# A change to a kernel

A Trainium2 kernel in raw Bass. Each change is traced through the code before it is run; then its result is given, and at the end why.

## The inputs

From the reference program:

~~~python
kernel_name = 'mk_decoder_postln_d2_seqx_r8_7ba2c5'
~~~

The reference program's inputs, by name, type and shape:

~~~text
x: float32 [4, 256, 128]
ctx_512: float32 [4, 1601, 64]
L0_attn_Wq: float32 [128, 128]
L0_attn_bq: float32 [128]
L0_attn_Wk: float32 [128, 128]
L0_attn_bk: float32 [128]
L0_attn_Wv: float32 [128, 128]
L0_attn_bv: float32 [128]
L0_attn_Wo: float32 [128, 128]
L0_attn_bo: float32 [128]
L0_xattn_Wk: float32 [128, 128]
L0_xattn_bk: float32 [128]
L0_xattn_Wq: float32 [128, 128]
L0_xattn_bq: float32 [128]
L0_xattn_Wv: float32 [128, 128]
L0_xattn_bv: float32 [128]
L0_xattn_Wck: float32 [64, 128]
L0_xattn_bck: float32 [128]
L0_xattn_Wcq: float32 [128, 128]
L0_xattn_bcq: float32 [128]
L0_xattn_Wcv: float32 [64, 128]
L0_xattn_bcv: float32 [128]
L0_xattn_Wp: float32 [128, 128]
L0_xattn_bp: float32 [128]
L0_ffn_Wg: float32 [8, 128]
L0_ffn_W1: float32 [8, 256, 128]
L0_ffn_b1: float32 [8, 256]
L0_ffn_W2: float32 [8, 256, 128]
L0_ffn_b2: float32 [8, 256]
L0_ffn_W3: float32 [8, 128, 256]
L0_ffn_b3: float32 [8, 128]
L1_attn_w_in: float32 [128, 256]
L1_attn_b_in: float32 [256]
L1_attn_w_gx: float32 [8, 32, 16]
L1_attn_b_gx: float32 [128]
L1_attn_w_ga: float32 [8, 32, 16]
L1_attn_b_ga: float32 [128]
L1_attn_a_real_param: float32 [128]
L1_attn_a_imag_param: float32 [128]
L1_attn_w_out: float32 [256, 128]
L1_attn_b_out: float32 [128]
L1_xattn_Wq: float32 [128, 128]
L1_xattn_bq: float32 [128]
L1_xattn_Wk: float32 [64, 128]
L1_xattn_bk: float32 [128]
L1_xattn_Wv: float32 [64, 128]
L1_xattn_bv: float32 [128]
L1_ffn_w1_w: float32 [512, 128]
L1_ffn_w1_s: float32 [512]
L1_ffn_w2_w: float32 [512, 128]
L1_ffn_w2_s: float32 [512]
L1_ffn_h1_w: float32 [512, 512]
L1_ffn_h1_s: float32 [512]
L1_ffn_h2_w: float32 [512, 512]
L1_ffn_h2_s: float32 [512]
L1_ffn_w3_w: float32 [128, 512]
L1_ffn_w3_s: float32 [128]
~~~

## The kernel

This version passes the check below. Parts that the changes do not touch are left out, as marked.

~~~python
from contextlib import ExitStack
import numpy as np
import concourse.bass as bass
from concourse import mybir
ALU = mybir.AluOpType
ACT = mybir.ActivationFunctionType
AX = mybir.AxisListType
F32 = mybir.dt.float32
BF16 = mybir.dt.bfloat16
F32R = mybir.dt.float32r
U32 = mybir.dt.uint32
NB, TQ, C = 4, 256, 128
T = NB * TQ
H, HD = 16, 8
TK, CC = 1601, 64
# ... lines 16 to 20 left out
ROWS = 6 * HD
KROWS = ROWS + 2
GROUP = 64
VW = HD + 1
E, DFF = 8, 256
HID = 512
CH = 512
NCH = T // CH
# ... lines 29 to 32 left out
PART_AT = (1, 2, 0)
KPART = (0, 0, 0, 1, 1, 2)
# ... lines 35 to 41 left out
EXP_LN = "natural_log_exp_and_others"
# ... lines 43 to 45 left out
def columns_of(tensor, widths):
    at, views = 0, []
# ... lines 48 to 51 left out
def decoder_program(nc, a, out):
    persistent = ExitStack()
    with persistent:
        def keep(name, shape, dt=F32):
            return persistent.enter_context(nc.sbuf_tensor(name, shape, dt))
# ... lines 57 to 59 left out
        def sems(stack, *names):
            made = [sem_owner[0].enter_context(nc.semaphore(n)) for n in names]
            if sem_owner[0] is first_sems:
                first_named.extend(made)
            return made
        X = keep("X", [C, T])
        R = keep("R", [C, T])
        base = keep("base", [128, a["base"].shape[1]])
        mean_out, averager, ident, biases = columns_of(base, [C, C, 128, len(BIAS_COLUMNS)])
        ctx_t = keep("ctx_t", [128, NB, TK])
        col = {n: biases[:, i:i + 1] for i, n in enumerate(BIAS_COLUMNS)}
        kc_scr = nc.dram_tensor("kc_scr", [NB, 64, 6, 2, TK], BF16).ap()
        xs_scr = {n: nc.dram_tensor(f"{n}_scr", [NB, 64, 6, 2, TQ], BF16).ap() for n in ("ks", "qs", "qc")}
        exp_scr = nc.dram_tensor("exp_scr", [E, 2, 128, 3 * DFF], F32).ap()
# ... lines 74 to 106 stand in the diff
            parts = pe, pe2, act, act2, dve, x_ready
            return (*parts, act_log, act_exp) if apart else parts
        b3 = keep("b3", [E, C])
        later = {n: keep(f"w_{n}", a[n].shape) for n in ("wg", "iota")}
        slots_scope = ExitStack()
        persistent.enter_context(slots_scope)
        def slot(name, shape, dt):
            return slots_scope.enter_context(nc.sbuf_tensor(name, shape, dt))
# ... lines 115 to 121 left out
        def held(scope, name, shape, dt=F32):
            return scope.enter_context(nc.sbuf_tensor(name, shape, dt))
        later.update({n: held(outputs_scope, f"w_{n}", a[n].shape) for n in ("spread", "wp", "wp_all")})
        later["ident"] = ident
        DEN = 4 * 2 * TQ // 128
# ... lines 127 to 139 left out
        with ExitStack() as st:
# ... lines 141 to 156 left out
            s1 = ps[:, 4:8, :].rearrange("p (n e) k -> p n e k", e=2)
# ... lines 158 to 234 left out
            pe_ln, pe_ln2, act_ln, act_ln2, dve_ln, x_ready = ln_parts(st, "ln1", by_chunk[:, :, 0], by_chunk[:, :, 1], g_r,
                                                                       buffers=(qsq, *ln1_buffers))
# ... lines 237 to 255 left out
            with nc.Block() as block:
                @block.sync
                def _(sp):
# ... lines 259 to 264 left out
                    def split_out(kind, b):
# ... lines 266 to 268 left out
                        for part, ready in enumerate(((j_hi, j + 1), (j_mid, j + 1), lows(j))):
                            sp.wait_ge(*ready)
                            for r in range(6):
                                if rows[r] == part:
                                    src = xk[:, part, q] if kind == "ks" else xq[:, PART_AT[part], ("qc", "qs").index(kind), q]
# ... lines 274 to 281 left out
                    def load_split(kind, m):
# ... lines 283 to 285 left out
                        for e in range(2):
                            row = 16 * g + HD * e
                            dst = ks[s][head_rows(e)] if kind == "ks" else qq[s][head_rows(e), ("qc", "qs").index(kind)]
                            src = xs_scr[kind][b, row:row + HD].rearrange("c r j t -> (c r) (j t)")
                            sp.dma_start(dst, src).then_inc(slot_in[s] if kind == "qc" else self_in[s], 16)
                    def max_rows(m):
                        s = m % SLOTS
                        sp.wait_ge(mrow_ready, m + 1)
                        for e in range(2):
                            for part in range(2):
                                at = GROUP * e + ROWS + part
                                sp.dma_start(qq[s][at:at + 1, :, :, :].rearrange("o k j (t q) -> o (k j t) q", t=2),
                                             mrow[s][8 * e:8 * e + 8, part, :]).then_inc(max_in[s], 16)
                    for c in range(NCH):
                        at = slice(c * CH, (c + 1) * CH)
# ... lines 301 to 339 left out
                def _(pool):
# ... lines 341 to 350 left out
                    def parts_out(b):
# ... lines 352 to 355 left out
                        for r in range(6):
                            src = (hi, mid, low)[KPART[r]]
# ... lines 358 to 386 left out
                    def split_slab(i):
# ... lines 388 to 390 left out
                        whole = min(w, TK - c0)
# ... lines 392 to 976 left out
        def right(name, shape, dt=F32):
# ... lines 978 to 981 left out
        up_in, down_in = ([persistent.enter_context(nc.semaphore(f"{n}_in{s}")) for s in range(2)] for n in ("up", "down"))
# ... lines 983 to 985 left out
def emit_rest(nc, a, out, keep, sems, first_sems, first_named, ln_parts, X, R, ctx_t, col, scopes, later, experts, b3,
# ... lines 987 to 989 left out
    def load_up(sp, e, s):
        for part in range(2):
            src = parts_of_all[part, bass.ds(e, 1), :, 0:2 * DFF].rearrange("o p n -> (o p) n")
            sp.dma_start(up_w[s][part][:].bitcast(F32), src).then_inc(up_in[s], 16)
        sp.dma_start(exp_bias[s][:], a["wexp"][bass.ds(e, 1), :, 3 * DFF:].rearrange("o p n -> (o p) n")).then_inc(up_in[s], 16)
    def load_down(sp, e, s):
        for part in range(2):
            src = parts_of_all[part, bass.ds(e, 1), :, 2 * DFF:].rearrange("o p n -> (o p) n")
# ... lines 998 to 1002 left out
    NM = HID // 128
# ... lines 1004 to 1006 left out
    with ExitStack() as st:
        def sb(name, shape, dt=F32):
            return st.enter_context(nc.sbuf_tensor(name, shape, dt))
# ... lines 1010 to 1013 left out
        w12 = sb("w12", [128, 8, 4])
# ... lines 1015 to 1019 left out
        NF = DFF // 128
        comb_bc = [sb(f"comb_bc{s}", [128, T]) for s in range(2)]
        sg = sb("sg", [128, 2, CH])
        hv = sb("hv", [128, 2, CH])
        whole = sb("whole4", [128, 4, CH])
        hh = [sb(f"hh_{part}", [128, 4, CH], F32R) for part in ("high", "low")]
        xa = [sb(f"x4_{part}", [C, T], F32R) for part in ("high", "low")]
        ln_buffers = [sb(f"ln_{n}", [C, T]) for n in ("sq", "ln", "rstd")]
        ps = st.enter_context(nc.psum_tensor("ps4", [128, 8, 512], F32))
        (r_kept, gates, chain, expd, combs, comb_ps, comb_sb, first_ps, stored) = sems(
            st, "r_kept", "gates", "b3_chain", "expd", "combs", "comb_ps", "comb_sb", "first_ps", "stored")
        comb_in = sems(st, "comb_in0", "comb_in1")
        (x_high, x_low, full_done, high_done, later_in, gv_ready, sg_done, hv_done, h_done, w3_done, out_done, r_ready) = sems(
            st, "b4_x_high", "b4_x_low", "b4_full", "b4_high", "b4_later", "gv_ready", "sg_done", "hv_done", "h_done", "w3_done", "moe_out", "b4_r")
        pe_ln2_c, pe_ln2_v, act_ln2_c, act_ln2_v, dve_ln2, x2_ready = ln_parts(
            st, "ln2", ps[:, 4:6, :], ps[:, 6:8, :], r_kept, buffers=ln_buffers, first=1)
        pe_ln, pe_ln2, act_ln, act_ln2, dve_ln, x_ready = ln_parts(
# ... lines 1037 to 1039 left out
        tiles = [(f, c) for f in range(NF) for c in range(NCH)]
        NT = len(tiles)
        with nc.Block() as block:
# ... lines 1043 to 1074 left out
            def _(pe):
# ... lines 1076 to 1099 left out
                def passes(o, weight, x, start):
                    pe.matmul(o, weight[0], x[0], start=start, stop=False, skip_group_check=True)
                    pe.matmul(o, weight[0], x[1], start=False, stop=False, skip_group_check=True)
                    return pe.matmul(o, weight[1], x[0], start=False, stop=True, skip_group_check=True)
                def up(i, s, k):
                    f, c = tiles[k]
                    done = i * (2 * NT) + (s * NT + k + 1)
                    pe.wait_ge(sg_done, done)
                    pe.wait_ge(hv_done, done)
                    for m in range(2):
                        at = m * DFF + f * 128
                        last = passes(ps[:, 2 * m + k % 2, :], [w[:, at:at + 128] for w in up_w[s]],
                                      [x[:, c * CH:(c + 1) * CH] for x in xa], True)
                    last.then_inc(gv_ready, 1)
# ... lines 1114 to 1151 left out
            def _(act):
                act.sem_inc(sg_done, GV_FREE)
                def x_part(c):
                    at = slice(c * CH, (c + 1) * CH)
# ... lines 1156 to 1164 left out
                def gate(i, s, k):
# ... lines 1166 to 1168 left out
                    act.activation(sg[:, k % 2, :], ps[:, k % 2, :], ACT.Silu,
                                   bias=exp_bias[s][:, f:f + 1]).then_inc(sg_done, 1)
# ... lines 1171 to 1195 left out
            def _(dve):
                dve.sem_inc(r_kept, NCH)
                dve.sem_inc(hv_done, GV_FREE)
                def x_part(c):
                    at = slice(c * CH, (c + 1) * CH)
# ... lines 1201 to 1241 left out
                def gated(i, s, k):
                    f, c = tiles[k]
                    dve.wait_ge(sg_done, i * (2 * NT) + (GV_FREE + s * NT + k + 1))
                    dve.scalar_tensor_tensor(out=hv[:, k % 2, :], in0=ps[:, 2 + k % 2, :],
                                             scalar=exp_bias[s][:, NF + f:NF + f + 1],
                                             in1=sg[:, k % 2, :], op0=ALU.add, op1=ALU.mult).then_inc(hv_done, 1)
# ... lines 1248 to 1284 left out
                for c in range(NCH):
                    dve.tensor_tensor(R[:, c * CH:(c + 1) * CH], ps[:, 4 + c, :], X[:, c * CH:(c + 1) * CH],
                                      ALU.add).then_inc(r_ready, 1)
# ... lines 1288 to 1290 left out
    with ExitStack() as st:
        def sb(name, shape, dt=F32):
            return st.enter_context(nc.sbuf_tensor(name, shape, dt))
# ... lines 1294 to 1305 left out
        high_w, low_w = ({n: sb(f"{part}_{n}", a[n].shape, F32R) for n in FFN_WEIGHTS} for part in ("high", "low"))
        with ExitStack() as whole_scope:
            ffn_w = {n: whole_scope.enter_context(nc.sbuf_tensor(f"w_{n}", a[n].shape, F32))[:] for n in ("w12", "w3")}
        hidden_parts = [sb(f"hidden{i}", [128, NM, CH], F32R) for i in range(3)]
        ln_buffers = [sb(f"ln456_{n}", [C, T]) for n in ("sq", "ln", "rstd")]
# ... lines 1311 to 1315 left out
        ps = st.enter_context(nc.psum_tensor("ps5", [128, 8, 512], F32))
        s1, s2, o_ps, fin = ps[:, 0:4, :], ps[:, 4:6, :], ps[:, 6, :], ps[:, 7, :]
# ... lines 1318 to 1321 left out
        pe_ln4, pe_ln4_v, act_ln4, act_ln4_v, dve_ln4, x4_ready = ln_parts(st, "ln4", ps[:, 6:8, :], ps[:, 0:2, :], r4_ready,
                                                                           buffers=ln_buffers)
# ... lines 1324 to 1330 left out
        nm = sb("nm6", [128, 2 * NB])
        nm_b = sb("nm_b6", [128, 2 * NB])
        rden, att = (later["carry"][:, i * 2 * TQ:(i + 1) * 2 * TQ].rearrange("p (s q) -> p s q", s=2) for i in range(2))
        (q_ps, q_sb, qk_ps, qk_sb, s1_ready, s1_red, row_ps, row_sb, s2_ready, exp_done, av_done, o_sb, fin_ps,
# ... lines 1335 to 1341 stand in the diff
        MAJOR_AT = {b: (2, 3) if b == 0 else (0, 2) for b in range(NB - 1)}
        xa = [[up_w[c][part] for c in range(NCH)] for part in range(2)]
        place = [[over_context(ctx_2, n, F32R) for n in range(2)], hidden_parts[1:],
                 [hidden_parts[0], qk[:].rearrange("p i n -> p (i n)").rearrange("p (m n) -> p m n", m=NM)]]
        def by_512(weight):
            whole = weight.rearrange("p i n -> p (i n)")
            return [whole[:, i * 512:(i + 1) * 512] for i in range(whole.shape[1] // 512)]
        order = ("h1w", "w12", "w3", "h2w")
        whole_w = {**in_context, **ffn_w}
# ... lines 1351 to 1375 stand in the diff
                for n in ffn_w:
                    pool.dma_start(ffn_w[n], a[n]).then_inc(ffn_in, 16)
                pool.wait_ge(ffn_in, 16 * len(ffn_w))
                for k, (c, m) in enumerate(tiles):
                    pool.wait_ge(high_done, k + 1)
                    pool.tensor_tensor(ha[c][1][:, m, :], whole[:, k % 4, :], ha[c][0][:, m, :],
                                       ALU.subtract).then_inc(ha_done, 1)
            @block.tensor
            def _(pe):
                for c in range(NCH):
                    for i in range(2):
                        pe.matmul(ps[:, 2 * c + i, :], win[:, i, :], X[:, c * CH:(c + 1) * CH],
                                  start=True, stop=True).then_inc(xh, 1)
                for c in range(NCH):
                    pe.wait_ge(xh_sb, 2 * c + 2)
                    for i in range(2):
                        for half, x in enumerate(("xre", "xim")):
# ... lines 1393 to 1401 left out
                pe.matmul(ps[:, 0, C:C + 1], wk[:], col["bq6"], start=True, stop=True).then_inc(qk_w_ps, 1)
# ... lines 1403 to 1409 left out
                def query_products(c, bank):
                    pe.wait_ge(x4_ready, c + 1)
                    pe.matmul(ps[:, bank, :], qk_w[:, 0:C], X[:, c * CH:(c + 1) * CH], start=True, stop=True).then_inc(qk_ps, 1)
# ... lines 1413 to 1418 left out
                def queries(c, bank):
                    pe.matmul(ps[:, bank, :], wq[:], X[:, c * CH:(c + 1) * CH], start=True, stop=True).then_inc(q_ps, 1)
# ... lines 1421 to 1432 left out
                def max_row(b):
                    pe.wait_ge(nm_done, b + 1)
                    if b >= 2:
                        pe.wait_ge(att_done, b - 1)
                    if b == 1:
                        pe.wait_ge(bkq_sb, NCH)
# ... lines 1439 to 1445 left out
                def scores_t(b, p):
                    k = b * PAIRS + p
                    pe.wait_ge(filled, k + 1)
                    at = slice(b * TQ, (b + 1) * TQ)
# ... lines 1450 to 1456 left out
                def outputs(b, p):
                    k = b * PAIRS + p
                    pe.wait_ge(exp_done, k + 1)
                    for t in range(2 * p, min(2 * p + 2, NKT)):
                        m = 128 if t < NKT - 1 else KLAST
                        side = slice(CC * (t % 2), CC * (t % 2 + 1))
# ... lines 1463 to 1465 left out
                def passes(o, weight, m, x, first, last):
                    high, low = (w[:, m * 128:(m + 1) * 128] for w in weight)
                    pe.matmul(o, high, x[0], start=first, stop=False)
                    pe.matmul(o, high, x[1], start=False, stop=False)
                    return pe.matmul(o, low, x[0], start=False, stop=last)
                def up(k):
                    c, m = tiles[k]
# ... lines 1473 to 1484 stand in the diff
                pe.wait_ge(chain[0], INPUTS + 1)
                keep_clock(8)
                state_products(0, range(4))
                keep_clock(2)
# ... lines 1489 to 1507 left out
                for b in range(NB):
                    for p in range(PAIRS):
                        if p + 1 < PAIRS:
# ... lines 1511 to 1517 left out
                        if b == 0 and p == 3:
                            pe.wait_ge(qk_sb, NCH)
                            queries(1, 7)
                        if b == 0 and p == 4:
                            bias_products(1, 7)
                        if b + 1 < NB and p in MAJOR_AT[b]:
                            query_major(b + 1, MAJOR_AT[b].index(p))
# ... lines 1525 to 1534 stand in the diff
                        scores_t(b + 1, 0)
                    if b == NB - 1:
                        up(0)
                    pe.wait_ge(o_sb, b + 1)
                    if b:
                        pe.wait_ge(att_done, b)
                    pe.matmul(fin[:, 0:TQ], wv[:], osb[:, b % 2, :], start=True, stop=True)
                    pe.wait_ge(added, (PAIRS - 1) * (b + 1))
# ... lines 1543 to 1576 stand in the diff
                act.activation(sp_[:, 0:1], col["a_real"], ACT.Abs).then_inc(act_chain, 1)
                act.wait_ge(act_chain, 1)
                act.activation(sp_[:, 1:2], sp_[:, 0:1], ACT.Exp, scale=-1.0).then_inc(act_chain, 1)
                act.wait_ge(act_chain, 2)
                act.activation(sp_[:, 2:3], sp_[:, 1:2], ACT.Ln, bias=col["one"]).then_inc(spc, 1)
                for c in range(NCH):
                    for i, (dst, b) in enumerate((("xre", "b_in0"), ("xim", "b_in1"))):
                        act.wait_ge(xh, 2 * c + i + 1)
                        act.activation(v[dst][:, c * CH:(c + 1) * CH], ps[:, 2 * c + i, :], ACT.Identity,
                                       bias=col[b]).then_inc(xh_sb, 1)
                for c in range(NCH):
                    for i, (dst, b) in enumerate((("gx", "bgx"), ("ga", "bga"))):
                        act.wait_ge(gate_ps, 2 * c + i + 1)
                        act.activation(v[dst][:, c * CH:(c + 1) * CH], ps[:, 4 + 2 * c + i, :], ACT.Sigmoid,
                                       bias=col[b]).then_inc(gate_sb, 1)
                act.preload_act_table_set(EXP_LN)
                act.wait_ge(spd, 1)
                for c in range(NCH):
                    s = slice(c * CH, (c + 1) * CH)
                    act.wait_ge(gate_sb, 2 * c + 2)
                    act.activation(v["nrm"][:, s], v["ga"][:, s], ACT.Exp, scale=sp_[:, 6:7]).then_inc(mags, 1)
                    act.activation(v["mag"][:, s], v["ga"][:, s], ACT.Exp, scale=sp_[:, 5:6]).then_inc(mags, 1)
# ... lines 1599 to 1603 left out
                for c in range(NCH):
# ... lines 1605 to 1607 left out
                    act.activation(v["s"][:, s], v["tau"][:, s], ACT.Sin, scale=PI).then_inc(trig, 1)
                    act.wait_ge(act_chain, 2 * c + 3)
                    act.activation(v["c"][:, s], v["tk"][:, s], ACT.Sin, scale=-PI, bias=col["half_pi"]).then_inc(trig, 1)
                    act.wait_ge(trig, 3 * c + 1)
                    act.activation(v["sq"][:, s], v["s"][:, s], ACT.Square).then_inc(act_chain, 1)
                    act.wait_ge(act_chain, 2 * c + 4)
                    act.activation(v["cs"][:, s], v["sq"][:, s], ACT.Identity, scale=-2.0, bias=col["one"]).then_inc(trig, 1)
# ... lines 1615 to 1619 left out
                def queries(c, bank):
                    act.wait_ge(q_ps, c + 1)
                    act.activation(q[:, c * CH:(c + 1) * CH], ps[:, bank, :], ACT.Identity, bias=col["bq6"]).then_inc(q_sb, 1)
                queries(0, 5)
                def weight_high_part(i):
                    if i == LOADED:
                        act.wait_ge(ffn_in, 16 * len(ffn_w))
                    act.activation(pieces[i][1], pieces[i][0], ACT.Copy).then_inc(weight_high, 1)
                def shifts(k):
# ... lines 1629 to 1631 left out
                    if k < 2:
                        act.wait_ge(*((qk_sb, 1), (r4_ready, NCH))[k])
# ... lines 1634 to 1639 left out
                for b in range(NB):
                    for p in range(PAIRS):
                        k = b * PAIRS + p
                        act.wait_ge(s2_ready, k + 1)
                        if k >= RING:
                            act.wait_ge(av_done, k - RING + 1)
                            before, step = divmod(k - RING, PAIRS)
                            act.wait_ge(added, (PAIRS - 1) * before + max(step, 1))
                        m, w = (128, 2 * TQ) if p < PAIRS - 1 or NKT % 2 == 0 else (KLAST, TQ)
                        act.activation(prob[0:m, k % RING].rearrange("p i q -> p (i q)")[:, 0:w], s2[0:m, k % 2, 0:w],
                                       ACT.Exp).then_inc(exp_done, 1)
                        if p < PAIRS - 2:
                            shifts(k + 2)
                        for i in HIGH_AT.get((b, p), ()):
                            weight_high_part(i)
                        if b == 0 and p == 0:
                            act_ln4(1)
                        if b == 0 and p == 1:
# ... lines 1658 to 1666 stand in the diff
                            shifts((b + 1) * PAIRS + p)
                act.preload_act_table(ACT.Silu)
                for k, (c, m) in enumerate(tiles):
# ... lines 1670 to 1703 stand in the diff
                dve.tensor_scalar(sp_[:, 3:4], col["a_real"], 0.0, None, ALU.max).then_inc(spe, 1)
                dve.wait_ge(spe, 1)
                dve.tensor_tensor(sp_[:, 4:5], sp_[:, 3:4], sp_[:, 2:3], ALU.add).then_inc(spe, 1)
                dve.wait_ge(spe, 2)
                dve.tensor_scalar(sp_[:, 5:6], sp_[:, 4:5], -8.0, None, ALU.mult)
                dve.tensor_scalar(sp_[:, 6:7], sp_[:, 4:5], -16.0, None, ALU.mult).then_inc(spd, 1)
                count = [0] * NCH
# ... lines 1711 to 1740 left out
                def norms(c):
# ... lines 1742 to 1744 left out
                    dve.tensor_scalar(w["t2"], w["nrm"], -1.0, 1.0, ALU.mult, ALU.add).then_inc(nrm_in, 1)
# ... lines 1746 to 1793 left out
                def output(c):
                    dve.wait_ge(states_ps, c + 1)
                    dve.scalar_tensor_tensor(out=R[:, c * CH:(c + 1) * CH], in0=ps[:, 4 + c, :], scalar=col["b_out"],
                                             in1=X[:, c * CH:(c + 1) * CH], op0=ALU.add, op1=ALU.add).then_inc(r4_ready, 1)
                def split_x(c):
                    at = slice(c * CH, (c + 1) * CH)
                    dve.wait_ge(x5_ready, c + 1)
                    dve.tensor_copy(xa[0][c][:], X[:, at]).then_inc(x_split, 1)
                    dve.wait_ge(x_split, 2 * c + 1)
                    dve.tensor_tensor(xa[1][c][:], X[:, at], xa[0][c][:], ALU.subtract).then_inc(x_split, 1)
                def split_qk(c, bank):
                    at = slice(c * CH, (c + 1) * CH)
                    dve.wait_ge(qk_ps, c + 1)
                    dve.tensor_scalar(qk_high[:, at], ps[:, bank, :], qk_w[:, C:C + 1], None, ALU.add).then_inc(qk_part, 1)
                    dve.wait_ge(qk_part, c + 1)
                    dve.scalar_tensor_tensor(out=qk_low[:, at], in0=ps[:, bank, :], scalar=qk_w[:, C:C + 1], in1=qk_high[:, at],
                                             op0=ALU.add, op1=ALU.subtract).then_inc(qk_sb, 1)
                def add(b, p):
                    k = b * PAIRS + p
                    dve.wait_ge(exp_done, k + 1)
                    if p == 1:
                        if b >= 2:
                            dve.wait_ge(fin_ps, b - 1)
                        dve.tensor_tensor(total[:, b % 2], prob[:, (k - 1) % RING], prob[:, k % RING], ALU.add).then_inc(added, 1)
                    elif p:
                        dve.wait_ge(added, (PAIRS - 1) * b + p - 1)
                        rows, sides = (slice(0, 128), slice(0, 2)) if p < PAIRS - 1 else (slice(0, KLAST), slice(0, 1))
                        dve.tensor_tensor(total[rows, b % 2, sides], total[rows, b % 2, sides], prob[rows, k % RING, sides],
                                          ALU.add).then_inc(added, 1)
                def bias_part(c, bank):
                    dve.wait_ge(bkq_ps, c + 1)
                    dve.tensor_copy(bkq[:, NB * c:NB * (c + 1)], ps[:, bank, BKQ_AT:BKQ_AT + NB]).then_inc(bkq_sb, 1)
                def maxima(b, tiles):
                    for t in tiles:
# ... lines 1828 to 1831 left out
                        dve.tensor_reduce(nm[:, n:n + 1], s1[:].rearrange("p b n -> p (b n)")[:, 0:TK], AX.X, ALU.max,
                                          negate=True).then_inc(s1_red, 1)
                    if t:
                        dve.wait_ge(bkq_sb, 1 + b // (NB // NCH))
                        dve.wait_ge(s1_red, n + 1)
                        dve.tensor_tensor(nm_b[:, n - 1:n + 1], nm[:, n - 1:n + 1], bkq[:, n - 1:n + 1],
                                          ALU.subtract).then_inc(nm_done, 1)
                def weight_low_part(i):
                    dve.wait_ge(weight_high, i + 1)
                    dve.tensor_tensor(pieces[i][2], pieces[i][0], pieces[i][1], ALU.subtract).then_inc(split, 1)
# ... lines 1842 to 1847 stand in the diff
                phases(1)
                inputs(0)
                states(0)
                turned_back(0)
# ... lines 1852 to 1856 left out
                turned_back(1, first=False)
                row(0)
                output(1)
                for b in range(NB):
                    for p in range(PAIRS):
                        if b + 1 < NB and p == PAIRS - 1:
                            row(b + 1)
                        add(b, p)
                        for i in LOW_AT.get((b, p), ()):
                            weight_low_part(i)
                        if b == 0 and p == 1:
                            dve_ln4(1)
                        if b == 0 and p == 2:
                            split_qk(1, 7)
                        if b == 0 and p == 4:
# ... lines 1872 to 1882 stand in the diff
                    dve.tensor_tensor(att[:, b % 2, :], fin[:, 0:TQ], rden[:, b % 2, :], ALU.mult).then_inc(att_done, 1)
                    dve.wait_ge(att_done, b + 1)
                    s = slice(b * TQ, (b + 1) * TQ)
                    last = dve.scalar_tensor_tensor(out=R[:, s], in0=att[:, b % 2, :], scalar=col["bv6"], in1=X[:, s],
# ... lines 1887 to 1904 stand in the diff
                        if m == 0 and place_read[c]:
                            dve.wait_ge(*place_read[c])
                        high, low = (part[:, m, :] for part in dst[c])
                        dve.tensor_copy(high, whole[:, k % 4, :]).then_inc(high_done, 1)
                        dve.wait_ge(high_done, base_count + k + 1)
# ... lines 1910 to 1923 stand in the diff
BIAS_COLUMNS = ("bq0", "bk0", "bo0", "bks", "bqs", "bqc", "bp", "eps", "a_real", "one", "b_in0", "b_in1", "bgx", "bga",
                "half_pi", "a_imag", "b_out", "bq6", "bk6", "bv6", *[f"{n}_{m}" for n in ("s1", "s2", "sh1", "sh2") for m in range(4)], "s3")
def laid_out(i):
    f = {k: np.asarray(v) for k, v in i.items()}
    f4 = np.float32
    order = np.array([8 * (4 * g + 2 * e + j) + c for g in range(4) for e in range(2) for c in range(8) for j in range(2)])
# ... lines 1930 to 1938 left out
    def rows_below(*parts):
        height = sum(p.shape[0] for p in parts)
# ... lines 1941 to 1945 left out
    def value_bias(name):
        bias = value_columns(f[name][None])
# ... lines 1948 to 1993 left out
    columns = {
# ... lines 1995 to 2000 left out
    for n, src in (("s1", "w1_s"), ("s2", "w2_s"), ("sh1", "h1_s"), ("sh2", "h2_s")):
# ... lines 2002 to 2017 left out
~~~

## The check

Each version is built for the chip and then run in the instruction-level simulator with its race detector on. The run must end, and the outputs must be finite and agree with the reference within bounds. A version can fail by a data race, a semaphore race, a deadlock, NaN or inf, wrong values, a read of memory that it has not written, or a refusal by the build. The simulator fills memory that was never written with NaN and refuses most reads of bytes that still belong to an earlier tile.

## Change 1, to the kernel above

~~~diff
--- before.py
+++ after.py
@@ -74,33 +74,36 @@
         comb_scr = nc.dram_tensor("comb_scr", [E, T], F32).ap()
         rden_scr = nc.dram_tensor("rden_scr", [NU, 4, 2 * TQ], F32).ap()
         ctx_scr = nc.dram_tensor("ctx_scr", [2, CC, NB, TKE], F32).ap()
-        def ln_parts(stack, tag, psum_c, psum_v, r_ready, apart=False, buffers=None, first=0):
+        def ln_parts(stack, tag, psum_c, psum_v, r_ready, apart=False, buffers=None, first=0, spans=None):
             sq, lnv, rstd = buffers or [stack.enter_context(nc.sbuf_tensor(f"{tag}_{n}", [C, T], F32)) for n in ("sq", "ln", "rstd")]
             centred, squared, var_ready, lnv_ready, rstd_ready, x_ready = sems(
                 stack, *[f"{tag}_{n}" for n in ("centred", "squared", "var", "lnv", "rstd", "x")])
+            columns = spans or [slice(c * CH, (c + 1) * CH) for c in range(NCH)]
+            if not spans:
+                psum_c, psum_v = ([p[:, c, :] for c in range(p.shape[1])] for p in (psum_c, psum_v))
             def pe(c):
                 nc.tensor.wait_ge(r_ready, c + 1)
-                nc.tensor.matmul(psum_c[:, c, :], mean_out, R[:, c * CH:(c + 1) * CH],
+                nc.tensor.matmul(psum_c[c], mean_out, R[:, columns[c]],
                                  start=True, stop=True).then_inc(centred, 1)
             def pe2(c):
                 nc.tensor.wait_ge(squared, c + 1 - first)
-                nc.tensor.matmul(psum_v[:, c, :], averager, sq[:, c * CH:(c + 1) * CH],
+                nc.tensor.matmul(psum_v[c], averager, sq[:, columns[c]],
                                  start=True, stop=True).then_inc(var_ready, 1)
             def act(c):
                 nc.scalar.wait_ge(centred, c + 1 - first)
-                nc.scalar.activation(sq[:, c * CH:(c + 1) * CH], psum_c[:, c, :], ACT.Square).then_inc(squared, 1)
+                nc.scalar.activation(sq[:, columns[c]], psum_c[c], ACT.Square).then_inc(squared, 1)
             def act_log(c):
-                s = slice(c * CH, (c + 1) * CH)
+                s = columns[c]
                 nc.scalar.wait_ge(var_ready, c + 1 - first)
-                nc.scalar.activation(lnv[:, s], psum_v[:, c, :], ACT.Ln, bias=col["eps"]).then_inc(lnv_ready, 1)
+                nc.scalar.activation(lnv[:, s], psum_v[c], ACT.Ln, bias=col["eps"]).then_inc(lnv_ready, 1)
             def act_exp(c):
-                s = slice(c * CH, (c + 1) * CH)
+                s = columns[c]
                 nc.scalar.wait_ge(lnv_ready, c + 1 - first)
                 nc.scalar.activation(rstd[:, s], lnv[:, s], ACT.Exp, scale=-0.5).then_inc(rstd_ready, 1)
             def dve(c):
-                s = slice(c * CH, (c + 1) * CH)
+                s = columns[c]
                 nc.vector.wait_ge(rstd_ready, c + 1 - first)
-                nc.vector.tensor_tensor(X[:, s], psum_c[:, c, :], rstd[:, s], ALU.mult).then_inc(x_ready, 1)
+                nc.vector.tensor_tensor(X[:, s], psum_c[c], rstd[:, s], ALU.mult).then_inc(x_ready, 1)
             def act2(c):
                 act_log(c)
                 act_exp(c)
@@ -1335,7 +1338,7 @@
          drec, added, att_done, r_ready, split, ffn_in, bkq_sb, nm_done, filled, qk_part, weight_high, bkq_ps) = sems(st, *[f"b6_{n}" for n in (
              "q_ps", "q_sb", "qk_ps", "qk_sb", "s1_ready", "s1_red", "row_ps", "row_sb", "s2_ready", "exp_done",
              "av_done", "o_sb", "fin_ps", "drec", "added", "att_done", "r", "split", "ffn_in", "bkq_sb", "nm_done", "filled", "qk_part", "weight_high", "bkq_ps")])
-        pe_ln5, pe_ln5_v, act_ln5, act_ln5_v, dve_ln5, x5_ready = ln_parts(st, "ln5", s1[:, 0:2, :], s1[:, 2:4, :], r_ready,
+        pe_ln5, pe_ln5_v, act_ln5, act_ln5_v, dve_ln5, x5_ready = ln_parts(st, "ln5", ps[:, 0:7:6, :], ps[:, 2:8:5, :], r_ready,
                                                                    buffers=ln_buffers)
         PAIRS = (NKT + 1) // 2
         BKQ_AT = 256
@@ -1351,25 +1354,30 @@
         pieces = [piece for n in order for piece in zip(by_512(whole_w[n]), by_512(high_w[n][:]), by_512(low_w[n][:]))]
         split_by = {n: sum(len(by_512(whole_w[k])) for k in order[:i + 1]) for i, n in enumerate(order)}
         LOADED = split_by["h1w"]
-        HIGH_AT = {(1, 0): (0,), (1, 2): (1,), (1, 4): (2,), (2, 0): (3,), (2, 2): (4,), (3, 0): (5,), (3, 1): (6,)}
-        LOW_AT = {(1, 1): (0,), (1, 3): (1,), (1, 5): (2,), (2, 1): (3,), (2, 3): (4,), (3, 1): (5,), (3, 2): (6,)}
+        HIGH_AT = {(1, 0): (0,), (1, 2): (1,), (1, 4): (2,), (2, 0): (3,), (2, 2): (4,), (2, 4): (5,), (3, 2): (6,)}
+        LOW_AT = {(1, 1): (0,), (1, 3): (1,), (1, 5): (2,), (2, 1): (3,), (2, 3): (4,), (2, 5): (5,), (3, 3): (6,)}
         ha, hb, hc = (place[0], place[1]), (place[2], place[0]), (place[1], place[2])
         whole = over_context(ctx_t, 0, F32)
         sg = total[:].rearrange("p s i q -> p s (i q)")
-        UP, H1, H2, Y = ((0, 2), (4, 5), (6, 7)), (1, 3), (6, 7), (0, 2)
+        UP = ((0, 2), (4, 5), (1, 3), (0, 2), (1, 3), (6, 7), (0, 2), (1, 3))
+        UP_FREED = (None, None, None, 1, 3, None, 4, 5)
+        H1, H2 = (4, 5, 0, 2), (6, 7)
+        ends = [slice(0, CH), slice(CH, CH + CH // 2), slice(CH + CH // 2, 2 * CH)]
+        Y, LN6_C, LN6_V = ([ps[:, bank, 0:end.stop - end.start] for bank, end in zip(banks, ends)]
+                           for banks in ((0, 2, 0), (4, 5, 7), (1, 3, 6)))
         (x_split, full_done, high_done, g1_done, g2_done, up_ps, sg_done, ha_done, h1_ps, hb_done, h2_ps, hc_done, y_ps, r7_ready, stored) = sems(
             st, *[f"b7_{n}" for n in ("x_split", "full_done", "high_done", "g1_done", "g2_done", "up_ps", "sg_done", "ha_done", "h1_ps", "hb_done", "h2_ps", "hc_done", "y_ps",
                                       "r", "stored")])
         pe_ln, pe_ln2, act_ln, _, dve_ln, x_ready, act_log, act_exp = ln_parts(
-            st, "ln6", ps[:, 4:6, :], ps[:, 6:8, :], r7_ready, apart=True, buffers=ln_buffers)
+            st, "ln6", LN6_C, LN6_V, r7_ready, apart=True, buffers=ln_buffers, spans=ends)
         tiles = [(c, m) for c in range(NCH) for m in range(NM)]
         with nc.Block() as block:
             @block.sync
             def _(sp):
-                for c in range(NCH):
+                for c, end in enumerate(ends):
                     sp.wait_ge(x_ready, c + 1)
-                    sp.dma_start(out[:, c * CH:(c + 1) * CH], X[:, c * CH:(c + 1) * CH]).then_inc(stored, 16)
-                sp.wait_ge(stored, 16 * NCH)
+                    sp.dma_start(out[:, end], X[:, end]).then_inc(stored, 16)
+                sp.wait_ge(stored, 16 * len(ends))
             @block.gpsimd
             def _(pool):
                 pool.wait_ge(states_ps, NCH)
@@ -1473,12 +1481,10 @@
                     pe.wait_ge(x_split, 2 * c + 2)
                     if k == 0:
                         pe.wait_ge(split, split_by["w12"])
-                    if k == 2:
-                        pe.wait_ge(att_done, NB)
-                    if k >= len(UP):
-                        pe.wait_ge(full_done, k - len(UP) + 1)
+                    if UP_FREED[k]:
+                        pe.wait_ge(full_done, UP_FREED[k])
                     for i in range(2):
-                        done = passes(ps[:, UP[k % len(UP)][i], :], (high_w["w12"][:, i, :], low_w["w12"][:, i, :]), m,
+                        done = passes(ps[:, UP[k][i], :], (high_w["w12"][:, i, :], low_w["w12"][:, i, :]), m,
                                       [part[c][:] for part in xa], True, True)
                     done.then_inc(up_ps, 1)
                 pe.wait_ge(gate_sb, 2 * NCH)
@@ -1525,10 +1531,10 @@
                         outputs(b, p)
                         if b + 1 < NB and p == PAIRS - 2:
                             max_row(b + 1)
-                        if b == NB - 1 and p == 0:
+                        if b == NB - 2 and p == 4:
                             pe.wait_ge(s1_red, 2 * NB)
                             pe_ln5(0)
-                        if b == NB - 1 and p == 2:
+                        if b == NB - 2 and p == PAIRS - 2:
                             pe_ln5_v(0)
                     if b + 1 < NB:
                         pe.wait_ge(row_sb, b + 2)
@@ -1543,34 +1549,65 @@
                     for i in range(2):
                         last = pe.matmul(fin[:, TQ:2 * TQ], ones[:], total[:, b % 2, i, :], start=(i == 0), stop=(i == 1))
                     last.then_inc(fin_ps, 1)
-                for k in range(1, len(tiles)):
+                def hidden_part(name, src, bank, k, i):
+                    c, m = tiles[k]
+                    return passes(ps[:, bank, :], (high_w[name][:, i, :], low_w[name][:, i, :]), m,
+                                  [part[:, i, :] for part in src[c]], i == 0, i == NM - 1)
+                def first_hidden(k):
+                    pe.wait_ge(ha_done, NM * (tiles[k][0] + 1))
+                    if k < 4:
+                        pe.wait_ge(full_done, 7)
+                    else:
+                        pe.wait_ge(g1_done, k - 3)
+                    for i in range(NM):
+                        done = hidden_part("h1w", ha, H1[k % 4], k, i)
+                    done.then_inc(h1_ps, 1)
+                def second_hidden(k):
+                    pe.wait_ge(hb_done, NM * (tiles[k][0] + 1))
+                    if k >= 2:
+                        pe.wait_ge(g2_done, k - 1)
+                    for i in range(NM):
+                        done = hidden_part("h2w", hb, H2[k % 2], k, i)
+                    done.then_inc(h2_ps, 1)
+                def last_layer(n):
+                    end = ends[n]
+                    c = end.start // CH
+                    at = slice(end.start - c * CH, end.stop - c * CH)
+                    for i in range(NM):
+                        pe.wait_ge(hc_done, NM * c + i + 1)
+                        done = passes(Y[n], (high_w["w3"][:, i, :], low_w["w3"][:, i, :]), 0,
+                                      [part[:, i, at] for part in hc[c]], i == 0, i == NM - 1)
+                    done.then_inc(y_ps, 1)
+                up(1)
+                up(2)
+                pe_ln5(1)
+                up(3)
+                pe_ln5_v(1)
+                pe.wait_ge(full_done, 2)
+                for i in range(NM):
+                    pe.wait_ge(ha_done, i + 1)
+                    for k in range(2):
+                        done = hidden_part("h1w", ha, H1[k], k, i)
+                        if i == NM - 1:
+                            done.then_inc(h1_ps, 1)
+                for k in range(NM, len(tiles)):
                     up(k)
-                    if k == 1:
-                        pe_ln5(1)
-                    if k == 2:
-                        pe_ln5_v(1)
-                def hidden(name, src, src_ready, banks, emptied, ready):
-                    for k, (c, m) in enumerate(tiles):
-                        pe.wait_ge(src_ready, NM * (c + 1))
-                        if k >= 2:
-                            pe.wait_ge(emptied, k - 1)
-                        for i in range(NM):
-                            done = passes(ps[:, banks[k % 2], :], (high_w[name][:, i, :], low_w[name][:, i, :]), m,
-                                          [part[:, i, :] for part in src[c]], i == 0, i == NM - 1)
-                        done.then_inc(ready, 1)
-                hidden("h1w", ha, ha_done, H1, g1_done, h1_ps)
+                for k in range(2, len(tiles)):
+                    first_hidden(k)
                 pe.wait_ge(split, split_by["h2w"])
-                hidden("h2w", hb, hb_done, H2, g2_done, h2_ps)
-                for c in range(NCH):
-                    pe.wait_ge(hc_done, NM * (c + 1))
-                    for i in range(NM):
-                        done = passes(ps[:, Y[c], :], (high_w["w3"][:, i, :], low_w["w3"][:, i, :]), 0,
-                                      [part[:, i, :] for part in hc[c]], i == 0, i == NM - 1)
-                    done.then_inc(y_ps, 1)
+                for k in range(6):
+                    second_hidden(k)
+                last_layer(0)
+                second_hidden(6)
                 pe_ln(0)
+                second_hidden(7)
+                pe_ln2(0)
+                last_layer(1)
+                last_layer(2)
                 pe_ln(1)
-                pe_ln2(0)
+                pe_ln(2)
                 pe_ln2(1)
+                pe_ln2(2)
             @block.scalar
             def _(act):
                 act.preload_act_table_set(EXP_LN)
@@ -1658,9 +1695,9 @@
                             act_ln4_v(1)
                         if b == 0 and p == 3:
                             queries(1, 7)
+                        if b == NB - 2 and p == PAIRS - 2:
+                            act_ln5(0)
                         if b == NB - 1 and p == 0:
-                            act_ln5(0)
-                        if b == NB - 1 and p == 2:
                             act_ln5_v(0)
                     if b + 1 < NB:
                         for p in range(2):
@@ -1670,34 +1707,38 @@
                     act.wait_ge(up_ps, k + 1)
                     if k >= 2:
                         act.wait_ge(full_done, k - 1)
-                    act.activation(sg[:, k % 2, :], ps[:, UP[k % len(UP)][0], :], ACT.Silu, scale=col[f"s1_{m}"]).then_inc(sg_done, 1)
-                    if k == 1:
+                    act.activation(sg[:, k % 2, :], ps[:, UP[k][0], :], ACT.Silu, scale=col[f"s1_{m}"]).then_inc(sg_done, 1)
+                    if k == 2:
                         act_ln5(1)
+                    if k == 3:
                         act.preload_act_table_set(EXP_LN)
                         act_ln5_v(1)
                         act.preload_act_table(ACT.Silu)
                 act.preload_act_table(ACT.Gelu)
                 def gelus(scale, banks, ready, done, read, read_before):
                     for k, (c, m) in enumerate(tiles):
+                        if scale == "sh2" and k == 7:
+                            act_ln(0)
                         act.wait_ge(ready, k + 1)
                         if k >= 4:
                             act.wait_ge(read, k - 3)
                         else:
                             act.wait_ge(*read_before[k])
-                        act.activation(whole[:, k % 4, :], ps[:, banks[k % 2], :], ACT.Gelu,
+                        act.activation(whole[:, k % 4, :], ps[:, banks[k % len(banks)], :], ACT.Gelu,
                                        scale=col[f"{scale}_{m}"]).then_inc(done, 1)
                         if scale == "sh1" and k < NM:
                             weight_high_part(split_by["w3"] + k)
                 gelus("sh1", H1, h1_ps, g1_done, hb_done, [(ha_done, 5 + k) for k in range(4)])
                 gelus("sh2", H2, h2_ps, g2_done, hc_done, [(hb_done, 5 + k) for k in range(4)])
-                act.preload_act_table_set("natural_log")
-                act_ln(0)
+                act.preload_act_table_set(EXP_LN)
+                act_log(0)
+                act_exp(0)
                 act_ln(1)
-                act_log(0)
+                act_ln(2)
                 act_log(1)
-                act.preload_act_table_set(EXP_LN)
-                act_exp(0)
                 act_exp(1)
+                act_log(2)
+                act_exp(2)
             @block.vector
             def _(dve):
                 dve.wait_ge(spc, 1)
@@ -1842,6 +1883,16 @@
                 def row(b):
                     dve.wait_ge(row_ps, b + 1)
                     dve.tensor_copy(shift[:, b % 2, :], fin[:, 0:TQ]).then_inc(row_sb, 1)
+                def gated(k):
+                    c, m = tiles[k]
+                    dve.wait_ge(sg_done, k + 1)
+                    if k >= 4:
+                        dve.wait_ge(ha_done, k - 3)
+                    dve.scalar_tensor_tensor(out=whole[:, k % 4, :], in0=ps[:, UP[k][1], :],
+                                             scalar=col[f"s2_{m}"], in1=sg[:, k % 2, :], op0=ALU.mult,
+                                             op1=ALU.mult).then_inc(full_done, 1)
+                    dve.wait_ge(full_done, k + 1)
+                    dve.tensor_copy(ha[c][0][:, m, :], whole[:, k % 4, :]).then_inc(high_done, 1)
                 phases(0)
                 norms(0)
                 norms(1)
@@ -1872,11 +1923,13 @@
                             bias_part(1, 7)
                         if b + 1 < NB and p in MAJOR_AT[b]:
                             maxima(b + 1, (MAJOR_AT[b].index(p),))
-                        if b == NB - 1 and p == 3:
+                        if b == NB - 1 and p == 1:
                             dve_ln5(0)
                             split_x(0)
                     dve.wait_ge(av_done, PAIRS * (b + 1))
                     dve.tensor_copy(osb[:, b % 2, :], o_ps[:, 0:TQ]).then_inc(o_sb, 1)
+                    if b == NB - 1:
+                        gated(0)
                     dve.wait_ge(fin_ps, b + 1)
                     dve.reciprocal(rden[:, b % 2, :], fin[:, TQ:2 * TQ]).then_inc(drec, 1)
                     dve.wait_ge(drec, b + 1)
@@ -1887,18 +1940,15 @@
                                                     op0=ALU.add, op1=ALU.add)
                     if b % 2:
                         last.then_inc(r_ready, 1)
-                for k, (c, m) in enumerate(tiles):
-                    if k == 2:
+                for k in range(1, len(tiles)):
+                    if k == NM:
                         dve_ln5(1)
                         split_x(1)
-                    dve.wait_ge(sg_done, k + 1)
-                    if k >= 4:
-                        dve.wait_ge(ha_done, k - 3)
-                    dve.scalar_tensor_tensor(out=whole[:, k % 4, :], in0=ps[:, UP[k % len(UP)][1], :],
-                                             scalar=col[f"s2_{m}"], in1=sg[:, k % 2, :], op0=ALU.mult,
-                                             op1=ALU.mult).then_inc(full_done, 1)
-                    dve.wait_ge(full_done, k + 1)
-                    dve.tensor_copy(ha[c][0][:, m, :], whole[:, k % 4, :]).then_inc(high_done, 1)
+                    gated(k)
+                def residual6(n):
+                    dve.wait_ge(y_ps, n + 1)
+                    dve.scalar_tensor_tensor(out=R[:, ends[n]], in0=Y[n], scalar=col["s3"],
+                                             in1=X[:, ends[n]], op0=ALU.mult, op1=ALU.add).then_inc(r7_ready, 1)
                 def split_layer(dst, done, ready, base_count, place_read):
                     for k, (c, m) in enumerate(tiles):
                         dve.wait_ge(ready, k + 1)
@@ -1910,14 +1960,15 @@
                         dve.tensor_tensor(low, whole[:, k % 4, :], high, ALU.subtract).then_inc(done, 1)
                         if dst is hb and k < NM:
                             weight_low_part(split_by["w3"] + k)
+                        if dst is hc and k == 5:
+                            residual6(0)
                 split_layer(hb, hb_done, g1_done, len(tiles), [None, (h1_ps, NM)])
                 split_layer(hc, hc_done, g2_done, 2 * len(tiles), [(h1_ps, 2 * NM), (h2_ps, NM)])
-                for c in range(NCH):
-                    dve.wait_ge(y_ps, c + 1)
-                    dve.scalar_tensor_tensor(out=R[:, c * CH:(c + 1) * CH], in0=ps[:, Y[c], :], scalar=col["s3"],
-                                             in1=X[:, c * CH:(c + 1) * CH], op0=ALU.mult, op1=ALU.add).then_inc(r7_ready, 1)
                 dve_ln(0)
+                residual6(1)
+                residual6(2)
                 dve_ln(1)
+                dve_ln(2)
 FOR_BLOCK_3 = ("spread", "wp", "wp_all", "wg", "iota")
 LATER = ("win", "wgate", "wout", "carry", "wq6", "wq6_t", "wk6", "wv6", "ones6", "ctx_k")
 FFN_WEIGHTS = ("w12", "h1w", "h2w", "w3")
~~~

### Trace

1. Hunks in the diff's order.
 - `ln_parts`: gains `spans`. PSUM operands become per-chunk lists, columns come from `columns`.
 - ln5: centred banks become `ps[:, 0:7:6, :]` (0 and 6), variance banks `ps[:, 2:8:5, :]` (2 and 7).
 - Tables: `HIGH_AT`, `LOW_AT`, `UP`, `UP_FREED`, `H1`, `H2`, `ends`, `Y`, `LN6_C`, `LN6_V`. ln6 and the output DMA go in three spans.
 - PE: `up` waits, ln5(0) moved into b=2, new tail order (`first_hidden`, `second_hidden`, `last_layer`).
 - ACT: ln5 and ln6 positions, `banks[k % len(banks)]`.
 - DVE: `gated` made a function, gated(0) inside the b loop, ln5(1) at k=4, `residual6`.

2. `ln_parts` without spans. `[p[:, c, :] for c in range(p.shape[1])]` gives the same views as the old `psum_c[:, c, :]`, and the tuple in the generator is evaluated before rebinding. With spans, `psum_c[c]` is a list item of width 512, 256, 256, matching `ends`. Slice counts: 0:7:6 gives {0, 6}, 2:8:5 gives {2, 7}; two chunks each. Shapes agree.

3. Early ln5(0). NKT is 13 for 1601 keys, so PAIRS = 7. Are banks 0 and 2 free at b=2, p=4?
 - `MAJOR_AT[2]` is (0, 2), so the last `query_major` is at b=2, p=2. PE waits `s1_red` 8 before `pe_ln5(0)`, and DVE reaches that count at p=2 of b=2. Banks 0 to 3 are then free.
 - R columns 0:512 come from b=0 and 1; `r_ready` reaches 1 at the end of b=1. DVE's next R writes are columns 512 up.
 - PE at p=5 runs `pe_ln5_v(0)` after `outputs(2,5)` and waits `squared` 1. ACT gives it at (2,5), after exp, waiting `centred` 1 from PE p=4. scores_t(2,5) and (2,6) are issued before that PE wait, so no cycle shows.
 - ACT at (3,0) waits `var_ready` 1; DVE at (3,1) waits `rstd_ready` 1. Both producers are earlier.
 - X 0:512 is overwritten at (3,1). The residuals of b=0 and 1 were earlier on DVE, and the query products of chunk 0 long before.

4. Weight pieces: h1w 4, w12 2, w3 1, h2w 4, so `split_by` = 4, 6, 7, 11. Piece 5 is high at (2,4), low at (2,5); piece 6 at (3,2), (3,3). Order stays ascending on both engines. up(0) wants `split` 6, reached at (2,5).

5. gated(0) inside b=3. Does DVE wait for something PE issues later? DVE copies `osb`, then waits `sg_done` 1; ACT needs `up_ps` 1; PE issues up(0) before `pe.wait_ge(o_sb, b + 1)`, needing only `x_split` 2 and `split` 6. No cycle.
 - `sg` lies over `total`. Silu(0) writes slot 0, last read by the b=2 denominator matmul, which PE issued before up(0); the Trainium skill's TensorE page says matmuls complete in program order. Slot 1, live for b=3, is written by silu(1) after `up_ps` 2, and up(1) follows the b=3 denominator matmul.
 - gated(0) writes `whole` over ctx_t and `ha[0][0]` over ctx_2. DVE has passed `av_done` 28, so all score and output matmuls are finished; the remaining PE work reads `wv`, `osb`, `ones`, `total`. The body of `over_context` is left out; its placement is unchanged.

6. Banks of `up`, by hand.
 - up(1), (4,5): s2 banks. PE has waited `exp_done` 28 in `outputs(3,6)`. Free.
 - up(2), (1,3): free since `s1_red` 8, as ln5 no longer uses 1 or 3.
 - pe_ln5(1), bank 6: `r_ready` 2 follows DVE's copy of `o_ps`. pe_ln5_v(1), bank 7: `r_ready` 2 follows DVE's reads of `fin`. This replaces the removed `att_done` wait.
 - up(3), (0,2): `full_done` 1, gated(0) done. up(4), (1,3): `full_done` 3, gated(2). up(5), (6,7): `x_split` 4 follows dve_ln5(1), which follows ACT's Ln read of bank 7. up(6): 4, gated(3). up(7): 5, gated(4).
 All match the previous owner.

7. Cycle check around ln5(1). PE's `pe_ln5_v(1)` waits `squared` 2; ACT gives it after silu(2), needing `up_ps` 3 and `centred` 2, both issued. Silu(3) needs `up_ps` 4, issued before the PE wait, and `full_done` 2. DVE runs gated(1) to gated(3), then ln5(1), then gated(4). PE's interleaved hidden loop wants `ha_done` 1 to 4 only, from gated(0) to gated(3). Up(4) then wants `x_split` 4, given at DVE k=4. Closed.

8. First hidden layer. Banks 4 and 5 were up(1)'s; `full_done` 2 frees them. The two interleaved accumulation groups sit in different banks, so neither start clears the other. k=2, 3 use banks 0 and 2, last held by up(6), freed at `full_done` 7. k=4 to 7 wait `g1_done` 1 to 4, for gelu(k-4) on the same bank. ACT reads `banks[k % 4]`: 4, 5, 0, 2 again. `h1_ps` rises in tile order, so `(h1_ps, NM)` still means ha[0] is read out.

9. Second hidden layer and tail. second_hidden(0), (1) use 6 and 7, last read by gated(5), covered by `full_done` 7. k=5 needs `g2_done` 4, k=6 needs 5, k=7 needs 6.
 - last_layer(0), bank 0: second_hidden(4) waited `hb_done` 8, hence all `g1_done`. It waits `hc_done` 1 to 4; those DVE steps need `g2_done` 4, given by ACT from h2 results already issued.
 - pe_ln(0) waits `r7_ready` 1. DVE runs residual6(0) after hc k=5, needing `g2_done` 6, from h2 tile 5, issued before last_layer(0). Does it need tile 6 or 7? No.
 - ACT at sh2 k=7 runs `act_ln(0)` before its `h2_ps` 8 wait; `centred` 1 is before second_hidden(7) on PE. pe_ln2(0) then waits `squared` 1. No cycle. Square under the Gelu set: the Trainium skill's ScalarE page says cheap functions appear in every set, though its list does not name square; ln5(1) uses it under Silu.

10. Split spans. last_layer(1): c=1, at 0:256, bank 2. last_layer(2): c = 768 // 512 = 1, at 256:512, bank 0, whose Y[0] was read before `r7_ready` 1, which PE waited on. LN6_C banks 4, 5, 7 and LN6_V banks 1, 3, 6: 6 and 7 held h2 results, all read before `hc_done` 8. DVE does dve_ln(0) first, wanting ACT's log(0) and exp(0), which need only pe_ln2(0). Then residuals give `r7_ready` 2 and 3; ACT squares 1 and 2, PE variances, logs and exps, in matching order. Output DMAs wait `x_ready` 1 to 3 and `stored` 48, covering 1024 columns.

11. Operands: each VectorE instruction of the change has at most one PSUM tensor input (`Y[n]` or a bank); matmuls write 512 or 256 columns inside one bank.

12. Weighing. No fault was found. The riskiest new access is gated(0) writing over context bytes inside the last b trip, closed by `dve.wait_ge(av_done, PAIRS * (b + 1))`; next is bank 6 and 7 reuse, closed by `r_ready` 2 and `x_split` 4. What remains is the left-out overlay code and the stepped PSUM slice. The forecast is a pass.

Verdict before the run: it passes the check (chance of passing: 85 in 100).

### Result

The version passed the check.

## Why change 1 passed

A near version read memory that it had not written, or went out of bounds:

~~~text
RuntimeError: Attempt to read data for sbuf tensor w_w3 (id: 143) accessed memory that's potentially conflicting with
  - hidden0 (line 1296, 
~~~

From that version to this one:

~~~diff
--- before.py
+++ after.py
@@ -1350,11 +1350,11 @@
             whole = weight.rearrange("p i n -> p (i n)")
             return [whole[:, i * 512:(i + 1) * 512] for i in range(whole.shape[1] // 512)]
-        order = ("h1w", "w12", "h2w", "w3")
+        order = ("h1w", "w12", "w3", "h2w")
         whole_w = {**in_context, **ffn_w}
         pieces = [piece for n in order for piece in zip(by_512(whole_w[n]), by_512(high_w[n][:]), by_512(low_w[n][:]))]
         split_by = {n: sum(len(by_512(whole_w[k])) for k in order[:i + 1]) for i, n in enumerate(order)}
         LOADED = split_by["h1w"]
-        HIGH_AT = {(1, 0): (0,), (1, 2): (1,), (1, 4): (2,), (2, 0): (3,), (2, 2): (4,), (2, 4): (5,)}
-        LOW_AT = {(1, 1): (0,), (1, 3): (1,), (1, 5): (2,), (2, 1): (3,), (2, 3): (4,), (2, 5): (5,)}
+        HIGH_AT = {(1, 0): (0,), (1, 2): (1,), (1, 4): (2,), (2, 0): (3,), (2, 2): (4,), (2, 4): (5,), (3, 2): (6,)}
+        LOW_AT = {(1, 1): (0,), (1, 3): (1,), (1, 5): (2,), (2, 1): (3,), (2, 3): (4,), (2, 5): (5,), (3, 3): (6,)}
         ha, hb, hc = (place[0], place[1]), (place[2], place[0]), (place[1], place[2])
         whole = over_context(ctx_t, 0, F32)
@@ -1598,5 +1598,4 @@
                 for k in range(6):
                     second_hidden(k)
-                pe.wait_ge(split, split_by["w3"])
                 last_layer(0)
                 second_hidden(6)
@@ -1728,6 +1727,6 @@
                         act.activation(whole[:, k % 4, :], ps[:, banks[k % len(banks)], :], ACT.Gelu,
                                        scale=col[f"{scale}_{m}"]).then_inc(done, 1)
-                        if scale == "sh1" and k <= NM:
-                            weight_high_part(split_by["w12"] + k)
+                        if scale == "sh1" and k < NM:
+                            weight_high_part(split_by["w3"] + k)
                 gelus("sh1", H1, h1_ps, g1_done, hb_done, [(ha_done, 5 + k) for k in range(4)])
                 gelus("sh2", H2, h2_ps, g2_done, hc_done, [(hb_done, 5 + k) for k in range(4)])
@@ -1960,6 +1959,6 @@
                         dve.wait_ge(high_done, base_count + k + 1)
                         dve.tensor_tensor(low, whole[:, k % 4, :], high, ALU.subtract).then_inc(done, 1)
-                        if dst is hb and k <= NM:
-                            weight_low_part(split_by["w12"] + k)
+                        if dst is hb and k < NM:
+                            weight_low_part(split_by["w3"] + k)
                         if dst is hc and k == 5:
                             residual6(0)
~~~

The place where it could most easily have broken is the lifetime of `w_w3`. `ffn_w` is allocated inside `with ExitStack() as whole_scope:`, which closes before `hidden_parts` is allocated, so the raw `w12` and `w3` bytes are free for later tensors; the message shows `hidden0` on those of `w3`. Every read of raw `w3` must therefore come before the first write of those tensors.

In this version `order = ("h1w", "w12", "w3", "h2w")` makes `w3` piece 6, and `(3, 2): (6,)` in `HIGH_AT` with `(3, 3): (6,)` in `LOW_AT` read it inside the attention loop. `hidden0` is `place[2][0]`, the high half of `hb[0]`, first written by `split_layer(hb, ...)`, which DVE issues long after `weight_low_part(6)`; that step waits `weight_high` 7, so the ACT read is finished too.

The near version put `w3` last. Its pieces 6 to 10 were read at `split_by["w12"] + k` inside the first gelu and `hb` loops, so raw `w3`, piece 10, was read at k = 4, after the k = 0 write of `hidden0`. The message, which is cut off, names `w_w3` and `hidden0`. What is now read there is `h2w`, which is not in `ffn_w`. The rule comes from the scopes in the code and from the message.

The trace in hindsight. The forecast was right. Step 4 comes nearest: it counts `split_by` = 4, 6, 7, 11 and places piece 6 at (3,2) and (3,3), which is the deciding fact. It asks whether order stays ascending and when `split` 6 is reached, and never whether raw `w3` dies under `hidden_parts`; step 12 names another access as riskiest. Step 5 rests on the left-out body of `over_context`, and step 4 takes the `w12` and h1w shapes from left-out lines. The result settles the doubts of step 12 about the overlay and the stepped PSUM slice in the simulator; Square under the Gelu set on the chip is not run.

To carry over. When a change moves the step that reads a staging tensor whose allocation scope has already closed, list the tensors allocated after that scope that lie on its bytes and check that the last raw read is finished before their first write.
